# A change to a kernel

A Trainium2 kernel in raw Bass. Each change is traced through the code before it is run; then its result is given, and at the end why.

## The inputs

From the reference program:

~~~python
kernel_name = 'mk_flamingo_gated_d4_seqx_r8_c46f9c'
~~~

The reference program's inputs, by name, type and shape:

~~~text
x: float32 [8, 256, 128]
ctx_1024: float32 [8, 256, 128]
mask_BxS2_ik0: int32 [8, 256]
g_xattn: float32 [4]
g_ffn: float32 [4]
L0_xattn_Wq: float32 [128, 128]
L0_xattn_bq: float32 [128]
L0_xattn_Wk: float32 [128, 128]
L0_xattn_bk: float32 [128]
L0_xattn_Wv: float32 [128, 128]
L0_xattn_bv: float32 [128]
L0_xattn_Wo: float32 [128, 128]
L0_xattn_bo: float32 [128]
L0_ffn_base_w: float32 [128, 128]
L0_ffn_base_b: float32 [128]
L0_ffn_lora_A: float32 [8, 128, 16]
L0_ffn_lora_B: float32 [8, 16, 128]
L0_ffn_router_w: float32 [8, 128]
L0_ffn_router_b: float32 [8]
L1_xattn_Wq: float32 [128, 128]
L1_xattn_Wk: float32 [128, 128]
L1_xattn_Wv: float32 [128, 128]
L1_xattn_bv: float32 [128]
L1_xattn_Wo: float32 [128, 128]
L1_xattn_bo: float32 [128]
L1_ffn_router_w: float32 [64, 128]
L1_ffn_e_bias: float32 [64]
L1_ffn_Wg: float32 [64, 128, 64]
L1_ffn_Wu: float32 [64, 128, 64]
L1_ffn_Wd: float32 [64, 64, 128]
L1_ffn_SWg: float32 [128, 128]
L1_ffn_SWu: float32 [128, 128]
L1_ffn_SWd: float32 [128, 128]
L2_xattn_w_q: float32 [128, 128]
L2_xattn_w_k: float32 [128, 128]
L2_xattn_w_v: float32 [128, 128]
L2_xattn_w_o: float32 [128, 128]
L2_ffn_router_w: float32 [128, 14]
L2_ffn_w1: float32 [14, 128, 256]
L2_ffn_b1: float32 [14, 256]
L2_ffn_w2: float32 [14, 256, 128]
L2_ffn_b2: float32 [14, 128]
L3_xattn_Wq: float32 [128, 128]
L3_xattn_Wk: float32 [128, 128]
L3_xattn_Wv: float32 [128, 128]
L3_xattn_Wo: float32 [128, 128]
L3_xattn_bq: float32 [128]
L3_xattn_bk: float32 [128]
L3_xattn_bv: float32 [128]
L3_xattn_bo: float32 [128]
L3_ffn_q_w: float32 [128, 128]
L3_ffn_q_b: float32 [128]
L3_ffn_k_w: float32 [128, 64]
L3_ffn_k_b: float32 [64]
L3_ffn_v_w: float32 [128, 64]
L3_ffn_v_b: float32 [64]
L3_ffn_o_w: float32 [128, 128]
L3_ffn_o_b: float32 [128]
L3_ffn_router_w: float32 [128, 8]
L3_ffn_router_b: float32 [8]
L3_ffn_w1: float32 [8, 128, 256]
L3_ffn_b1: float32 [8, 256]
L3_ffn_w2: float32 [8, 256, 128]
L3_ffn_b2: float32 [8, 128]
~~~

## The kernel

This version passes the check below. Parts that the changes do not touch are left out, as marked.

~~~python
from contextlib import ExitStack
import concourse.bass as bass
from concourse import mybir
F32 = mybir.dt.float32
F16 = mybir.dt.float16
BF16 = mybir.dt.bfloat16
I32 = mybir.dt.int32
ACT = mybir.ActivationFunctionType
ALU = mybir.AluOpType
AX = mybir.AxisListType
P = 128
B, S, D = 8, 256, 128
T = B * S
NT = T // P
CH = 512
NC = T // CH
H, DH = 16, 8
EPS = 1e-5
BIG = float(2.0 ** 100)
# ... lines 20 to 26 left out
    dict(causal="incl", keymask=True, dk=8, dv=8, gate=0),
    dict(causal="strict", keymask=False, dk=8, dv=8, gate=1),
    dict(causal=None, keymask=True, dk=8, dv=8, gate=2),
    dict(causal="incl", keymask=False, dk=8, dv=8, gate=3),
    dict(causal=None, keymask=False, dk=4, dv=4, gate=None),
]
MOE = [
    dict(E=8, J=1, f=ACT.Identity),
    dict(E=64, J=32, f=ACT.Silu),
    dict(E=14, J=28, f=ACT.Gelu),
    dict(E=8, J=16, f=ACT.Gelu),
# ... lines 38 to 42 left out
W_OFF, n = {}, 0
for _l in range(5):
    for _k in "qkvo":
        W_OFF[_k, _l] = n
        n += D
for _k in ("base", "loraA", "loraB"):
    W_OFF[_k] = n
# ... lines 50 to 53 left out
W_N = n
C_OFF, n = {}, 0
for _l in range(5):
    for _k in "qk":
        C_OFF[_k, _l] = n
# ... lines 59 to 66 left out
C_N = C_OFF["zero"] + 4
R_OFF, n = {}, 0
for _l in range(5):
    for _k in "vo":
        R_OFF[_k, _l] = n
        n += D
for _k, _w in (("base", D), (("r", 0), 8), (("r", 3), 8), ("ebias", 64), ("g", 8)):
    R_OFF[_k] = n
    n += _w
R_N = n
# ... lines 77 to 82 stand in the diff
        def sb(name, shape, dt=F32):
            return ctx.enter_context(nc.sbuf_tensor(name, shape, dt))
        def sem(name):
            return ctx.enter_context(nc.semaphore(name))
        ps = ctx.enter_context(nc.psum_tensor("ps", [P, 8, CH], F32))
        x = sb("x", [P, NT * D])
        xn = sb("xn", [P, NT * D])
        xnT = sb("xnT", [P, T])
        ctxT = sb("ctxT", [P, T])
        ao = sb("ao", [P, T])
        xh = ao[:].bitcast(F16).rearrange("p (a t) -> p a t", a=2)
        wp = sb("wp", [P, W_N])
        wf = sb("wf", [P, WF])
        cols = sb("cols", [P, C_N])
        rows = sb("rows", [P, R_N])
        b2 = sb("b2", [28, 2, D])
        b2h = sb("b2h", [28, 2, 2, D], F16)
        ident = sb("ident", [P, P])
# ... lines 101 to 107 stand in the diff
        V = sb("V", [P, NT, H, VW])
        stats = sb("stats", [P, NT, 6])
        mom = sb("mom", [P, 6, NT])
        rstd = sb("rstd", [P, NT])
        neghalf = sb("neghalf", [P, NT])
        top = sb("top", [P, NT, 8])
        small = sb("small", [P, 4, NT, 8])
        coefT = sb("coefT", [P, T], F16)
        biasrow = coefT[0:H, :]
        Qs = sb("Qs", [P, 4, 4, S], F16)
        Ks = sb("Ks", [P, 4, 4, S], F16)
# ... lines 119 to 123 left out
        work = sb("work", [P, 5248])
# ... lines 125 to 133 left out
        hparts = work[:, 2048:4096].bitcast(F16).rearrange("p (r k c) -> p r k c", r=4, k=2)
        yT = work[:, 4096:4608]
        scrQ = nc.dram_tensor("scrQ", [4, 32, 4, T], F16, kind="Internal").ap()
        scrK = nc.dram_tensor("scrK", [4, 32, 4, T], F16, kind="Internal").ap()
        scrC = nc.dram_tensor("scrC", [64, T], F32, kind="Internal").ap()
        crows = xn[0:64, :].rearrange("p (c k) -> p c k", c=NC)
        cwide = Qs[:].rearrange("p b a t -> p (b a t)").bitcast(F32).rearrange("p (k c) -> p k c", k=4)
        wsem = [sem(f"experts_loaded{l}") for l in range(4)]
        s_coef = sem("coefs_written")
        crows_late = Ks[:].rearrange("p b a t -> p (b a t)").bitcast(F32)[0:64, :].rearrange("p (c k) -> p c k", c=NC)
# ... lines 144 to 149 stand in the diff
        for l in range(4):
# ... lines 151 to 156 stand in the diff
            else:
                expert_stage(nc, st, sem, l)
        with nc.Block() as block:
            @block.sync
            def _(sp):
                sp.dma_start(out.rearrange("b (t p) d -> p (b t) d", p=P),
                             x[:].rearrange("p (t d) -> p t d", d=D)).then_inc(s_out, 16)
                sp.wait_ge(s_out, 16)
class StageSemaphores:
    COUNT = 44
# ... lines 167 to 169 left out
        self.first = []
# ... lines 171 to 174 left out
    def next_stage(self):
        for s in self.open:
            self.nc.release_semaphore(s)
        last = range(self.first[self.turn], self.first[self.turn] + self.COUNT)
        self.open, self.used, self.turn = [], 0, 1 - self.turn
        return last
    def __call__(self, name):
        assert self.used < self.COUNT
        s = self.nc.alloc_semaphore(name=name, num=self.first[self.turn] + self.used)
# ... lines 184 to 186 left out
def bc(ap, shape):
    return ap.to_broadcast(shape)
def setup_stage(nc, st, dr, sem):
    ps, x, wp, cols, rows, b2 = (st[k] for k in ("ps", "x", "wp", "cols", "rows", "b2"))
    ao, ctxT, ident, work, xnT = st["ao"], st["ctxT"], st["ident"], st["work"], st["xnT"]
    maskrow, mask16 = work[0:1, 2048:4096].bitcast(I32), work[0:16, 4096:4224].bitcast(I32)
    keeprow = xnT[0:1, 0:1024].bitcast(BF16)
    ones = xnT[0:1, 1024:1088].bitcast(BF16)
    keep16 = xnT[0:16, 1088:1216]
    qrows, krows = st["sel"][0:32, 0:T], st["sel"][0:28, T:2 * T]
    s_in = sem("set_loaded")
    s_mask = sem("set_masks_loaded")
    s_keys = sem("set_key_masks_loaded")
    s_ctx, s_x = sem("set_ctx_loaded"), sem("set_x_loaded")
# ... lines 201 to 206 stand in the diff
        def _(sp):
            sp.dma_start(ao[:].rearrange("p (t d) -> p t d", d=D),
                         dr["ctx"].rearrange("b (t p) d -> p (b t) d", p=P)).then_inc(s_ctx, 16)
            sp.dma_start(ident[:], dr["ident"]).then_inc(s_ctx, 16)
            sp.dma_start(maskrow, dr["mask"].rearrange("b (o s) -> o (b s)", o=1)).then_inc(s_keys, 16)
# ... lines 212 to 217 stand in the diff
            sp.dma_start(b2[:], dr["b2"].rearrange("a e d -> e a d")).then_inc(s_in, 16)
            sp.wait_ge(s_qrows, 1)
            sp.wait_ge(s_krows, 1)
            for i in range(4):
                sp.dma_start(st["scrQ"][i, 24:32].rearrange("r a t -> (r a) t"), qrows).then_inc(st["s_const"], 16)
                sp.dma_start(st["scrK"][i, 25:32].rearrange("r a t -> (r a) t"), krows).then_inc(st["s_const"], 16)
        @block.tensor
        def _(pe):
            pe.wait_ge(s_ctx, 32)
            for c in range(NC):
                for k in range(4):
                    t = 4 * c + k
                    ins = pe.transpose(ps[:, c, k * P:(k + 1) * P], ao[:, t * D:(t + 1) * D], ident[:])
                ins.then_inc(s_t, 1)
            pe.wait_ge(s_kept, 2)
            for c in range(NC):
# ... lines 234 to 244 stand in the diff
            pool.wait_ge(s_var, 1)
            pool.tensor_tensor(st["rstd"][:], st["mom"][:, 5, :], st["neghalf"][:], ALU.pow)
        @block.scalar
        def _(act):
            for i in range(4):
                r = slice(32 * i, 32 * i + 32)
                for odd in range(2):
                    act.dma_start(st["maskf"][r, odd], dr["causal"].rearrange(
                        "(c r two) m k -> two r c m k", c=2, two=2)[odd]).then_inc(s_mask, 16)
                    act.dma_start(st["placef"][r, odd], dr["ident"].rearrange(
                        "(c r two) k -> two r c k", c=2, two=2)[odd]).then_inc(s_mask, 16)
            for c in range(NC):
                act.wait_ge(s_t, c + 1)
                act.copy(ctxT[:, c * CH:(c + 1) * CH], ps[:, c, :]).then_inc(s_copied, 1)
            for c in range(NC):
                act.wait_ge(s_spread, c + 1)
                act.copy(st["keep"][:, c * CH:(c + 1) * CH], ps[:, 4 + c, :])
            act.wait_ge(s_in, 64)
            act.activation(st["gate"][:], rows[:, R_OFF["g"]:R_OFF["g"] + 8], ACT.Tanh)
        @block.vector
        def _(dve):
# ... lines 266 to 268 left out
            dve.memset(st["sel"][0:4, 0:T], HALF).then_inc(s_qrows, 1)
# ... lines 270 to 279 left out
            dve.tensor_scalar(st["placef"][:, 1], st["placef"][:, 1], float(2.0 ** -40), None,
                              ALU.mult).then_inc(s_scaled, 1)
            dve.drain()
            for kind in range(3):
                dve.scalar_tensor_tensor(st["maskq"][:, :, kind, :], even[:, :, 2 - kind, :], 1.0 / BIG,
                                         odd[:, :, 2 - kind, :], ALU.mult, ALU.add)
            dve.wait_ge(s_x, 16)
            for c in range(NC):
                chunk_statistics(nc, st, dve, c)
# ... lines 289 to 294 stand in the diff
            dve.tensor_tensor(st["b2h"][:, 1], b2[:], st["b2h"][:, 0], ALU.subtract)
def chunk_statistics(nc, st, dve, c):
    for t in range(4 * c, 4 * c + 4):
        dve.bn_stats(st["stats"][:, t, :], st["x"][:, t * D:(t + 1) * D])
FIRST_TILES, LAST_TILES = slice(0, 12), slice(12, 16)
def variance(nc, st, dve, at, s_var):
    stats, mom = st["stats"], st["mom"]
# ... lines 302 to 310 left out
    dve.scalar_tensor_tensor(mom[:, 5, at], mom[:, 3, at], 0.25, mom[:, 2, at], ALU.mult, ALU.add).then_inc(s_var, 1)
def added_chunk(nc, st, dve, c, s_var):
    dve.drain()
    chunk_statistics(nc, st, dve, c)
    if c == NC - 2:
        variance(nc, st, dve, FIRST_TILES, s_var)
    if c == NC - 1:
        variance(nc, st, dve, LAST_TILES, s_var)
def inverse_deviation(st, pool, s_var):
    for n, at in enumerate((FIRST_TILES, LAST_TILES)):
        pool.wait_ge(s_var, n + 1)
        pool.tensor_tensor(st["rstd"][:, at], st["mom"][:, 5, at], st["neghalf"][:, at], ALU.pow)
def apply_norm(st, dve, c, s_xn):
    for t in range(4 * c, 4 * c + 4):
        tile = slice(t * D, (t + 1) * D)
        ins = dve.tensor_scalar(st["xn"][:, tile], st["x"][:, tile], st["mom"][:, 4, t:t + 1],
                                st["rstd"][:, t:t + 1], ALU.subtract, ALU.mult)
    ins.then_inc(s_xn, 1)
def turn_normed(st, pe, c, bank, s_xn, s_xt):
    pe.wait_ge(s_xn, c + 1)
    for k in range(4):
        t = 4 * c + k
        ins = pe.transpose(st["ps"][:, bank, k * P:(k + 1) * P], st["xn"][:, t * D:(t + 1) * D], st["ident"][:])
    ins.then_inc(s_xt, 1)
def copy_normed(st, act, c, bank, s_xt, s_xc):
    act.wait_ge(s_xt, c + 1)
    act.copy(st["xnT"][:, c * CH:(c + 1) * CH], st["ps"][:, bank, :]).then_inc(s_xc, 1)
# ... lines 338 to 341 left out
def load_experts(nc, st, sp, l, dr):
    for i, k in enumerate(("wg", "wu", "wd") if l == 1 else ("w1", "w2")):
        n = MOE[l]["cols"]
        sp.dma_start(st["wf"][:, i * n:(i + 1) * n], dr[f"L{l}_{k}"]).then_inc(st["wsem"][l], 16)
# ... lines 346 to 366 left out
PARTS = [("k", 0), ("k", 1), ("q", 0), ("k", 2), ("q", 1), ("k", 3), ("q", 2), ("q", 3)]
def attention_stage(nc, st, sem, a, dr):
    ended = sem.next_stage()
    own = a == 4
    att = ATT[a]
    causal, masked = att["causal"], att["keymask"]
    ps, wp, cols, rows, V, kf, parts, biasrow = (
        st[k] for k in ("ps", "wp", "cols", "rows", "V", "kf", "parts", "biasrow"))
    Qs, Ks, prob, ao, outT, rsum, xnT = (st[k] for k in ("Qs", "Ks", "prob", "ao", "outT", "rsum", "xnT"))
    maskq, place, bmax, mx, mxT, ident = (st[k] for k in ("maskq", "place", "bmax", "mx", "mxT", "ident"))
    x, wf, whi, keep = (st[k] for k in ("x", "wf", "whi", "keep"))
# ... lines 378 to 384 left out
    s_xn, s_xt, s_xc, s_var = (sem(f"p{a}_{k}") for k in ("xn", "xt", "xc", "var"))
    projected, high, low, low_masked, kept = (
        sem(f"p{a}_{k}") for k in ("projected", "high", "low", "low_masked", "kept"))
    written = [sem(f"p{a}_written{k}") for k in range(4)]
# ... lines 389 to 397 left out
    turned = sem(f"a{a}_turned")
    o_turned, o_copied, o_projected = (sem(f"o{a}_{k}") for k in ("turned", "copied", "projected"))
    layer, first_unit, cut, origin = SPLIT[a]
    wsem = st["wsem"][layer]
# ... lines 402 to 418 left out
    with nc.Block() as block:
        @block.tensor
        def _(pe):
            def project(p):
                kind, c = PARTS[p]
# ... lines 424 to 449 left out
            def row_piece(n, i, j):
                slot, at, r = where(n, i)
                bank = 2 * (ROWS_AT[n] % 2) + i
                M, q, k = ps[:, bank, :], Qs[r, slot, at, :], Ks[r, slot, at, :]
# ... lines 454 to 457 left out
                else:
                    c = j - 2
                    kind = maskq[r, c, 0:2, 64 * c:128] if causal == "strict" else \
# ... lines 461 to 465 left out
            def score_piece(m, i, j):
                slot, at, r = where(m, i)
                bank = 4 + (2 * m + i) % 3
                M, q, k = ps[:, bank, :], Qs[r, slot, at, :], Ks[r, slot, at, :]
# ... lines 470 to 615 left out
        def _(dve):
# ... lines 617 to 668 left out
            def add_output(c):
# ... lines 670 to 688 left out
                xc = x[:, c * CH:(c + 1) * CH]
                dve.scalar_tensor_tensor(xc, fresh, st["gate"][:, a:a + 1], xc, ALU.mult, ALU.add)
# ... lines 691 to 715 left out
        def _(pool):
            pool.sem_clear(ended)
            for p in range(len(PARTS)):
                if by_pool(p):
                    pool.wait_ge(high, p + 1)
                    pool.tensor_tensor(parts[:, p % 4, 1, :], kf[:, PARTS[p][1], :], parts[:, p % 4, 0, :],
                                       ALU.subtract).then_inc(low_masked, 1)
            wparts = wf[:].bitcast(F16).rearrange("p (c two) -> p two c", two=2)
            for u in range(NUNIT):
# ... lines 725 to 732 left out
                pool.tensor_scalar(to.rearrange("p a q i -> p a i q"),
                                   bm[:, :, 0:2].rearrange("p (a i) q -> p a i q", a=2), 1.0 / HALF, None,
                                   ALU.mult).then_inc(max_ready, 1)
                if u < first_unit:
                    continue
                if u == first_unit:
                    pool.wait_ge(wsem, 16 * MOE[layer]["mats"])
                at = slice(origin + cut * (u - first_unit),
                           min(origin + cut * (u - first_unit + 1), MOE[layer]["mats"] * MOE[layer]["cols"]))
                part = whi[:, 0:at.stop - at.start]
# ... lines 743 to 751 left out
        def _(sp):
            def write(p):
                kind, c = PARTS[p]
                scr, groups = {"k": (st["scrK"], (0, 2, 1)), "q": (st["scrQ"], (0, 1, 2))}[kind]
                tokens = slice(c * CH, (c + 1) * CH)
                for n, g in enumerate(groups):
# ... lines 758 to 761 left out
                    sp.dma_start(scr[:, 8 * g:8 * g + 8, :, tokens].rearrange("i d a t -> (d a) i t"),
                                 parts[:, p % 4, n // 2, :]).then_inc(written[p % 4], 16)
            def load(b):
                for kind in "kq":
                    p = PARTS.index((kind, b // 2))
                    sp.wait_ge(written[p % 4], 48 * (p // 4 + 1))
# ... lines 768 to 781 left out
            write(6)
            load(3)
            write(7)
            def maxima(u):
                sp.wait_ge(max_turned, u + 1)
                b, half = u // 2, u % 2
                rows_of = Qs[25:128:32, b % 4, 2 * half:2 * half + 2, :].rearrange("i a (c b r) -> i b (a c) r", c=2, b=4)
                for k in range(4):
# ... lines 790 to 797 stand in the diff
                    b = (n - 19) // 8 + 4
                    for i in range(2):
                        sp.wait_ge(scored[i], 8 * (b - 3))
                    load(b)
            maxima(NUNIT - 1)
            for k in range(2):
                sp.wait_ge(max_in[k], 64 * (NUNIT // 2))
def route_stage(nc, st, sem, l, dr):
    ended = sem.next_stage()
    ps, xnT, wp, rows, rt, top, small, coef = (
        st[k] for k in ("ps", "xnT", "wp", "rows", "rt", "top", "small", "coef"))
    E = MOE[l]["E"]
    own = l == 3
    s_xn, s_xt, s_xc = (sem(f"r{l}_{k}") for k in ("xn", "xt", "xc"))
    s_l, s_d, s_a, s_c, s_t = (sem(f"r{l}_{k}") for k in ("logits", "shifted", "exps", "coefs", "turned"))
    lg = ps[:, 0:2, :].rearrange("p b c -> p (b c)")[:, 0:NT * E].rearrange("p (t e) -> p t e", e=E)
    A, Bf, Cf, Df = (rt[:, i, :, 0:E] for i in range(4))
    xh = st["xh"]
    s_xh = sem(f"r{l}_x_first")
    s_copied = sem(f"r{l}_rows_copied")
    s_rows = sem(f"r{l}_rows_turned")
    crows = st["crows"] if l == 1 else st["crows_late"]
    def wide(v, e=E):
        return bc(v.rearrange("p (t o) -> p t o", o=1), [P, NT, e])
    with nc.Block() as block:
        @block.sync
        def _(sp):
            if l >= 1:
                for c in range(NC):
                    sp.wait_ge(s_copied, c + 1)
                    sp.dma_start(st["scrC"][0:E, c * CH:(c + 1) * CH], crows[0:E, c, :]).then_inc(st["s_coef"], 16)
        @block.tensor
        def _(pe):
            if not own:
                for c in range(NC):
                    turn_normed(st, pe, c, 4 + c, s_xn, s_xt)
            for t in range(NT):
                if not own and t % 4 == 0:
                    pe.wait_ge(s_xc, t // 4 + 1)
                ins = pe.matmul(lg[:, t, :], xnT[:, t * P:(t + 1) * P], wp[:, W_OFF["r", l]:W_OFF["r", l] + E],
                                start=True, stop=True)
            ins.then_inc(s_l, 1)
            pe.wait_ge(s_c, 1)
            if l >= 1:
                for t in range(NT):
                    ins = pe.transpose(ps[0:E, 4 + t // 4, t % 4 * P:(t % 4 + 1) * P], Bf[:, t, :], st["ident"][:])
                    if t % 4 == 3:
                        ins.then_inc(s_rows, 1)
            if l == 1:
                return
            turned = ps[:, 2:4, :].rearrange("p b c -> p (b c)").bitcast(F16)
            for t in range(NT):
                ins = pe.transpose(turned[0:2 * E, t * P:(t + 1) * P], coef[:, t, 0:2 * E], st["identh"][:])
            ins.then_inc(s_t, 1)
        @block.gpsimd
        def _(pool):
            pool.sem_clear(ended)
            if l > 0:
                for c in range(NC):
                    pool.wait_ge(s_xh, c + 1)
                    sl = slice(c * CH, (c + 1) * CH)
                    pool.tensor_tensor(xh[:, 1, sl], xnT[:, sl], xh[:, 0, sl], ALU.subtract)
        @block.scalar
        def _(act):
# ... lines 862 to 864 left out
            if l > 0:
                for c in range(NC):
                    if not own:
                        act.wait_ge(s_xc, c + 1)
# ... lines 869 to 882 left out
            turned = ps[:, 2:4, :].rearrange("p b c -> p (b c)").bitcast(F16)
            act.copy(st["coefT"][0:2 * E, :], turned[0:2 * E, :])
        @block.vector
        def _(dve):
# ... lines 887 to 937 left out
            else:
# ... lines 939 to 947 left out
                dve.tensor_tensor(Bf, A, wide(top[:, :, 0]), ALU.subtract).then_inc(s_d, 1)
# ... lines 949 to 962 left out
            if l != 2:
# ... lines 964 to 971 left out
                dve.tensor_scalar(s1, s1, scale, None, ALU.mult)
                dve.drain()
                dve.tensor_tensor(Bf, Bf, wide(s1), ALU.mult)
                dve.drain()
            if l == 1:
                dve.sem_inc(s_c, 1)
                return
# ... lines 979 to 984 stand in the diff
    E = MOE[0]["E"]
    up, acted, weighed, down = (sem(f"e0_{k}") for k in ("up", "copied", "weighed", "down"))
    s_var = sem("e0_var")
    GB, CB, YB = 0, 2, 4
    g = st["gate"][:, 4:5]
    base, down_w, up_w = (wp[:, W_OFF[k]:W_OFF[k] + D] for k in ("base", "loraB", "loraA"))
    with nc.Block() as block:
        @block.gpsimd
        def _(pool):
            pool.sem_clear(ended)
            inverse_deviation(st, pool, s_var)
        @block.tensor
        def _(pe):
# ... lines 998 to 1004 stand in the diff
                pe.matmul(ps[:, CB + c % 2, :], sel[0:2 * E, SEL_OFF[0]:SEL_OFF[0] + P], coefT[0:2 * E, chunk],
                          start=True, stop=True).then_inc(up, 1)
            do_up(0)
            for c in range(NC):
                if c + 1 < NC:
                    do_up(c + 1)
                for k in range(4):
# ... lines 1012 to 1017 left out
                ins.then_inc(down, 1)
        @block.scalar
        def _(act):
            for c in range(NC):
                if c >= 2:
                    act.wait_ge(weighed, c - 1)
                act.wait_ge(up, c + 1)
                act.copy(hid[:, c % 2, 0, :], ps[:, GB + c % 2, :]).then_inc(acted, 1)
        @block.vector
        def _(dve):
            x3 = x[:].rearrange("p (t d) -> p t d", d=D)
            bias = st["rows"][:, R_OFF["base"]:R_OFF["base"] + D].rearrange("p (o d) -> p o d", o=1)
            dve.scalar_tensor_tensor(x3, bc(bias, [P, NT, D]), g, x3, ALU.mult, ALU.add)
            def weigh(c):
                dve.wait_ge(acted, c + 1)
                if c >= 2:
                    dve.wait_ge(down, c - 1)
                dve.tensor_tensor(hid[:, c % 2, 1, :], hid[:, c % 2, 0, :], ps[:, CB + c % 2, :],
                                  ALU.mult).then_inc(weighed, 1)
            def add(c):
                dve.wait_ge(down, c + 1)
                xc = x[:, c * CH:(c + 1) * CH]
# ... lines 1040 to 1048 left out
def expert_stage(nc, st, sem, l):
    ended = sem.next_stage()
    ps, x, xn, xh, wf, cols, hid, hparts, yT, sel, coefT, b2h = (
        st[k] for k in ("ps", "x", "xn", "xh", "wf", "cols", "hid", "hparts", "yT", "sel", "coefT", "b2h"))
    m_ = MOE[l]
    E, f, N, per = m_["E"], m_["f"], m_["blocks"], 1 if l == 1 else 2
# ... lines 1055 to 1057 left out
    up, acted, weighed, first, second, down = (
        sem(f"e{l}_{k}") for k in ("up", "activated", "weighed", "first_part", "second_part", "down"))
    copied, turned, added, s_var = (sem(f"e{l}_{k}") for k in ("y_copied", "y_turned", "y_added", "var"))
    GB, UB, CB, YB = 0, 2, 4, 6
# ... lines 1062 to 1066 left out
    wparts = wf[:].bitcast(F16).rearrange("p (c two) -> p two c", two=2)
    PRODUCTS = ((0, 0), (0, 1), (1, 0))
# ... lines 1069 to 1074 left out
    def weight_parts(which, part, j):
        return wparts[:, part, bass.ds(j * P + which * N * P, P)]
    def steps(c, eng, body):
        for s in range(lead):
            body(s, s)
        with eng.Fori(0, (N - lead) // TURNS) as it:
            for k in range(TURNS):
                body(it * TURNS + (lead + k), lead + k)
    with nc.Block() as block:
        @block.sync
        def _(sp):
            sp.wait_ge(st["s_coef"], 16 * NC * l)
            if not gated:
                for q in range(NC * E):
                    if q >= 4:
                        sp.wait_ge(weighed, 2 * q - 4)
                    sp.dma_start(cwide[:, q % 4, :], scrC[q % E, q // E * CH:(q // E + 1) * CH].partition_broadcast(
                        P)).then_inc(coefs_in[q % 4], 16)
                return
            for c in range(NC):
                for j in range(N - 1):
                    if 32 * c + j >= 4:
                        sp.wait_ge(weighed, 2 + N * c + j - 2 if j >= 4 else 2 + N * c - 3 + j)
                    for half in range(2):
                        sp.dma_start(cwide[64 * half:64 * half + 64, j % 4, :],
                                     scrC[2 * j + half, c * CH:(c + 1) * CH].partition_broadcast(64)).then_inc(
                                         coefs_in[j % 4], 16)
        @block.gpsimd
        def _(pool):
            pool.sem_clear(ended)
            pool.sem_inc(second, 2)
            def split(c, s, r):
                m = N * c
                pool.wait_ge(first, s + (m + 1))
                pool.tensor_tensor(hparts[:, (m + r) % 4, 1, :], weighted(m + r),
                                   hparts[:, (m + r) % 4, 0, :], ALU.subtract).then_inc(second, 1)
            for c in range(NC):
                steps(c, pool, lambda s, r: split(c, s, r))
            if l < 3:
                inverse_deviation(st, pool, s_var)
        @block.tensor
        def _(pe):
            pe.sem_inc(down, 4)
# ... lines 1118 to 1122 left out
            def do_up(c, s, r):
                m = N * c
                pe.wait_ge(weighed, s + (m + 1))
                if gated:
                    product(ps[:, UB + (m + r) % 2, :], 1, s, c)
                ins = product(ps[:, GB + (m + r) % 2, :], 0, s, c)
                ins.then_inc(up, 1)
            def do_down(c, s, r, opens, closes):
                m = N * c
                pe.wait_ge(second, s + (m + 3))
                for i, (wpart, hpart) in enumerate(PRODUCTS):
                    ins = pe.matmul(ps[:, YB + c % 2, :], weight_parts(m_["mats"] - 1, wpart, s),
                                    hparts[:, (m + r) % 4, hpart, :], start=(opens and i == 0),
                                    stop=(closes and i == 2))
                ins.then_inc(down, 1)
            def turn(c):
                pe.wait_ge(copied, c + 1)
# ... lines 1140 to 1142 left out
                ins.then_inc(turned, 1)
# ... lines 1144 to 1165 left out
        def _(act):
            def activate(c, s, r):
# ... lines 1168 to 1170 left out
                bias = 0.0 if l < 2 else cols[:, bass.ds(s + C_OFF["b1", l], 1)]
                act.activation(act_out(m + r), ps[:, GB + (m + r) % 2, :], f,
                               bias=bias).then_inc(acted, 1)
# ... lines 1174 to 1178 left out
            def copy_output(c):
                if c > 0:
                    act.wait_ge(turned, c)
                act.wait_ge(down, N * (c + 1) + 4)
                act.copy(yT, ps[:, YB + c % 2, :]).then_inc(copied, 1)
# ... lines 1184 to 1194 left out
        def _(dve):
# ... lines 1196 to 1217 left out
            def add(c):
                dve.wait_ge(turned, c + 1)
                xc = x[:, c * CH:(c + 1) * CH]
# ... lines 1221 to 1229 left out
def kernel(**inputs):
# ... lines 1231 to 1236 left out
    def pad_heads(w):
        return np.concatenate([w.reshape(w.shape[0], H, 4), np.zeros((w.shape[0], H, 4), np.float32)],
                              axis=2).reshape(w.shape[0], H * DH)
# ... lines 1240 to 1244 left out
    bias = [{k: a[f"L0_xattn_b{k}"][None] for k in "qkvo"},
# ... lines 1246 to 1256 left out
    cols = []
# ... lines 1258 to 1271 left out
    sel = np.zeros((P, SEL_N), np.float16)
    for l in range(4):
        E = MOE[l]["E"]
# ... lines 1275 to 1283 left out
    causal = np.stack([np.where(m > 0, 0.0, -BIG).astype(np.float32) for m in (low, strict, strict0)], axis=1)
# ... lines 1285 to 1288 left out
    b2 = np.zeros((2, 28, D), np.float32)
# ... lines 1290 to 1304 left out
    dr = {k: nc.dram_tensor(f"in_{k}", v.shape, mybir.dt.from_np(v.dtype), kind="ExternalInput").ap()
          for k, v in arrays.items()}
# ... lines 1307 to 1310 left out
~~~

## The check

Each version is built for the chip and then run in the instruction-level simulator with its race detector on. The run must end, and the outputs must be finite and agree with the reference within bounds. A version can fail by a data race, a semaphore race, a deadlock, NaN or inf, wrong values, a read of memory that it has not written, or a refusal by the build. The simulator fills memory that was never written with NaN and refuses most reads of bytes that still belong to an earlier tile.

## Change 1, to the kernel above

~~~diff
--- before.py
+++ after.py
@@ -77,6 +77,9 @@
 SEL_OFF = {0: 0, 1: 128, 2: 128 + 32 * 128, 3: 128 + 32 * 128 + 14 * 128}
 SEL_N = 128 * (1 + 32 + 14 + 8)
 WF = 3 * 33 * 128
+TILES = NT + 13
+SLOTS = TILES * P
+GROUPS = (TILES + 3) // 4
 SPLIT = {0: (1, 7, 528, 0), 1: (1, 0, 495, 9 * 528), 2: (2, 5, 652, 0), 3: (3, 8, 256, 0), 4: (3, 0, 128, 8 * 256)}
 def build(nc, dr, out):
     with ExitStack() as ctx:
@@ -101,7 +104,12 @@
         identh = sb("identh", [P, P], F16)
         maskq = sb("maskq", [P, 2, 3, P], BF16)
         place = sb("place", [P, 2, P], BF16)
-        sel = sb("sel", [P, SEL_N], F16)
+        sel = sb("sel", [P, 2 * T], F16)
+        before = sb("before", [P, P], F16)
+        ones16 = sb("ones16", [P, P], F16)
+        count = sb("count", [P, 32])
+        tri = sb("tri", [P, 14, 14])
+        zeros = sb("zeros", [P, P])
         keep = sb("keep", [P, T], BF16)
         qkeep = sb("qkeep", [P, NT])
         gate = sb("gate", [P, 8])
@@ -144,6 +152,9 @@
         weighted_ring = Ks[:].rearrange("p b a t -> p (b a t)").bitcast(F32).rearrange("p (k c) -> p k c", k=4)
         s_out = sem("s_out")
         s_const = sem("fixed_rows_written")
+        s_zero = sem("slots_zeroed")
+        scrX = nc.dram_tensor("scrX", [SLOTS, D], F32, kind="Internal").ap()
+        scrY = nc.dram_tensor("scrY", [SLOTS, D], F32, kind="Internal").ap()
         st = dict(locals())
         sem = StageSemaphores(nc)
         setup_stage(nc, st, dr, sem)
@@ -151,6 +162,9 @@
             attention_stage(nc, st, sem, l, dr)
             if l == 3:
                 attention_stage(nc, st, sem, 4, dr)
+            if l == 2:
+                sorted_stage(nc, st, sem, dr)
+                continue
             route_stage(nc, st, sem, l, dr)
             if l == 0:
                 adapter_stage(nc, st, sem)
@@ -201,6 +215,7 @@
     s_t, s_copied = sem("set_transposed"), sem("set_ctx_copied")
     s_scaled, s_var = sem("set_places_scaled"), sem("set_var")
     s_qrows, s_krows = sem("set_q_rows"), sem("set_k_rows")
+    s_strict, s_u = sem("set_strict_loaded"), sem("set_strict_turned")
     s_kept, s_spread, s_q = sem("set_keep_rows"), sem("set_keep_spread"), sem("set_q_mask_turned")
     with nc.Block() as block:
         @block.sync
@@ -212,6 +227,7 @@
             sp.dma_start(mask16, dr["mask"].rearrange("b (t p) -> (b t) p", p=P)).then_inc(s_keys, 16)
             sp.dma_start(x[:].rearrange("p (t d) -> p t d", d=D),
                          dr["x"].rearrange("b (t p) d -> p (b t) d", p=P)).then_inc(s_x, 16)
+            sp.dma_start(work[:, 4224:4352], dr["causal"][:, 1, :]).then_inc(s_strict, 16)
             sp.dma_start(wp[:], dr["wpack"]).then_inc(s_in, 16)
             sp.dma_start(cols[:], dr["cols"]).then_inc(s_in, 16)
             sp.dma_start(rows[:], dr["rows"].partition_broadcast(P)).then_inc(s_in, 16)
@@ -234,11 +250,22 @@
                 pe.matmul(ps[:, 4 + c, :], ones, keeprow[:, c * CH:(c + 1) * CH], start=True, stop=True).then_inc(s_spread, 1)
             pe.wait_ge(s_copied, 1)
             pe.transpose(ps[:, 0, 0:NT], keep16, ident[0:16, 0:16]).then_inc(s_q, 1)
+            pe.wait_ge(s_copied, 2)
+            pe.wait_ge(s_strict, 16)
+            pe.transpose(ps[:, 1, 0:P], work[:, 4224:4352], ident[:]).then_inc(s_u, 1)
         @block.gpsimd
         def _(pool):
             pool.memset(krows, -HALF).then_inc(s_krows, 1)
             pool.memset(st["mx"][:], 0.0)
             pool.memset(st["V"][:], 1.0)
+            pool.memset(st["zeros"][:], 0.0)
+            pool.memset(st["ones16"][:], 1.0)
+            pool.memset(st["tri"][:], 0.0)
+            for j in range(TILES):
+                pool.memset(st["count"][:, j:j + 1], float(j))
+            pool.drain()
+            for e in range(14):
+                pool.memset(st["tri"][:, e, 0:e + 1], 1.0)
             pool.wait_ge(s_mask, 256)
             pool.wait_ge(s_scaled, 1)
             pool.tensor_tensor(st["place"][:], st["placef"][:, 0], st["placef"][:, 1], ALU.add)
@@ -289,6 +316,8 @@
             variance(nc, st, dve, slice(0, NT), s_var)
             dve.wait_ge(s_q, 1)
             dve.tensor_copy(st["qkeep"][:], ps[:, 0, 0:NT])
+            dve.wait_ge(s_u, 1)
+            dve.tensor_scalar(st["before"][:], ps[:, 1, 0:P], 0.0, None, ALU.is_equal)
             dve.wait_ge(s_in, 64)
             dve.tensor_copy(st["b2h"][:, 0], b2[:])
             dve.drain()
@@ -790,8 +819,10 @@
                     sp.dma_start(rows_of[:, k], mxT[32 * k:32 * k + 4, u % 2]).then_inc(max_in[u % 2], 16)
             for n in range(NPAIR + 2):
                 if a == 0 and n == 56:
-                    for first, last in ((0, SEL_OFF[1]), (SEL_OFF[2], SEL_N)):
-                        sp.dma_start(st["sel"][:, first:last], dr["sel"][:, first:last]).then_inc(st["wsem"][0], 16)
+                    sp.dma_start(st["sel"][:, 0:P], dr["sel"][:, 0:P]).then_inc(st["wsem"][0], 16)
+                    sp.dma_start(st["scrX"].rearrange("(j p) d -> p j d", p=P),
+                                 st["zeros"][:].rearrange("p (o d) -> p o d", o=1).to_broadcast([P, TILES, D])).then_inc(
+                                     st["s_zero"], 16)
                 if n >= 6 and n % 4 == 2:
                     maxima((n - 6) // 4)
                 if n >= 19 and n % 8 == 3 and (n - 19) // 8 + 4 < B:
@@ -979,6 +1010,266 @@
             dve.tensor_copy(coef[:, :, 0:E], Bf)
             dve.drain()
             dve.tensor_tensor(coef[:, :, E:2 * E], Bf, coef[:, :, 0:E], ALU.subtract).then_inc(s_c, 1)
+def sorted_stage(nc, st, sem, dr):
+    ended = sem.next_stage()
+    l, E, N = 2, 14, 28
+    ps, x, xn, xnT, wp, cols, work, top, small = (
+        st[k] for k in ("ps", "x", "xn", "xnT", "wp", "cols", "work", "top", "small"))
+    sel, Qs, Ks, scrX, scrY = (st[k] for k in ("sel", "Qs", "Ks", "scrX", "scrY"))
+    s_xn, s_xt, s_xc, s_var = (sem(f"m_{k}") for k in ("xn", "xt", "xc", "var"))
+    logits, picked, ranked, placed, numbered = (
+        sem(f"m_{k}") for k in ("logits", "picked", "ranked", "placed", "numbered"))
+    shifted, exps, b2_in, b2_split = (sem(f"m_{k}") for k in ("shifted", "exps", "b2_loaded", "b2_split"))
+    scattered, written = sem("m_scattered"), sem("m_written")
+    gathered = [sem(f"m_gathered{c}") for c in range(NC)]
+    sorted_in = [sem(f"m_sorted_in{g}") for g in range(GROUPS)]
+    turned, first, second = (sem(f"m_{k}") for k in ("sorted_turned", "sorted_first", "sorted_second"))
+    up, acted, split, down, copied = (sem(f"m_{k}") for k in ("up", "activated", "hidden_split", "down", "y_copied"))
+    def part(at, n):
+        return work[:, at:at + n]
+    A, Bx, Dm, t1 = (part(at, NT * E).rearrange("p (t e) -> p t e", e=E) for at in (0, 256, 512, 768))
+    cmp = part(1024, E * 16).rearrange("p (e k) -> p e k", k=16)
+    trit = part(1280, E * E).rearrange("p (e k) -> p e k", k=E)
+    cmp2 = work[0:1, 1536:1536 + TILES * E].rearrange("p (j e) -> p j e", e=E)
+    h32 = part(2048, 768).rearrange("p (r c) -> p r c", r=3)
+    hparts = part(2816, 768).bitcast(F16).rearrange("p (r k c) -> p r k c", r=3, k=2)
+    M = part(3584, 112).bitcast(F16).rearrange("p (t e) -> p t e", e=E)
+    share, tiles, ends, start = (part(at, E) for at in (3712, 3728, 3744, 3760))
+    posf, total, coefg = (part(at, NT) for at in (3776, 3824, 3808))
+    pos = part(3792, NT).bitcast(mybir.dt.uint32)
+    owner = work[0:1, 3904:3904 + TILES]
+    at256 = work[0:1, 3840:3840 + TILES].bitcast(I32)
+    at2 = work[0:1, 3872:3872 + TILES].bitcast(I32)
+    ys = part(4096, 1024).rearrange("p (k c) -> p k c", k=2)
+    only = small[:, 3, :, :]
+    xhi, xlo = (q[:].rearrange("p b a t -> p (b a t)") for q in (Qs, Ks))
+    b2row = Ks[:].rearrange("p b a t -> p (b a t)").bitcast(F32)[0:1, 0:E * D]
+    b2w = sel[0:1, 0:2 * E * D].rearrange("p (e k d) -> p e k d", e=E, k=2)
+    b2flat = sel[0:1, 0:2 * E * D]
+    lg = ps[:, 0, 0:NT * E].rearrange("p (t e) -> p t e", e=E)
+    rank = ps[:, 1, 0:(NT + 1) * E].rearrange("p (t e) -> p t e", e=E)
+    wparts = st["wf"][:].bitcast(F16).rearrange("p (c two) -> p two c", two=2)
+    PRODUCTS = ((0, 0), (0, 1), (1, 0))
+    LAGT = 2
+    HB, YB = 2, 5
+    g = st["gate"][:, 4 + l:5 + l]
+    def in_group(gr):
+        return min(4, TILES - 4 * gr)
+    def sorted32(gr):
+        at = (xnT if gr < 4 else st["ao"])[:, gr % 4 * CH:gr % 4 * CH + in_group(gr) * D]
+        return at
+    def wide(v, e):
+        return bc(v.rearrange("p (t o) -> p t o", o=1), [P, v.shape[1], e])
+    with nc.Block() as block:
+        @block.tensor
+        def _(pe):
+            for c in range(NC):
+                turn_normed(st, pe, c, 4 + c, s_xn, s_xt)
+            for t in range(NT):
+                if t % 4 == 0:
+                    pe.wait_ge(s_xc, t // 4 + 1)
+                ins = pe.matmul(lg[:, t, :], xnT[:, t * P:(t + 1) * P], wp[:, W_OFF["r", l]:W_OFF["r", l] + E],
+                                start=True, stop=True)
+            ins.then_inc(logits, 1)
+            pe.wait_ge(picked, 1)
+            pe.matmul(rank[:, 0:NT, :], st["before"][:], M, start=True, stop=False)
+            pe.matmul(rank[:, NT, :], st["ones16"][:], M[:, 0, :], start=False, stop=False)
+            for t in range(NT):
+                last = NT if t == 0 else NT + 1
+                ins = pe.matmul(rank[:, t + 1:last, :], st["ones16"][:],
+                                bc(M[:, t:t + 1, :], [P, last - t - 1, E]), start=False, stop=(t == NT - 1))
+            ins.then_inc(ranked, 1)
+            pe.wait_ge(numbered, 1)
+            expert = [pe.value_load(at256[:, j:j + 1], min_val=0, max_val=13 * 256) for j in range(TILES)]
+            def turn_sorted(gr):
+                pe.wait_ge(sorted_in[gr], 16)
+                if gr == 0:
+                    pe.wait_ge(placed, 1)
+                if gr >= 2:
+                    pe.wait_ge(second, gr - 1)
+                at = sorted32(gr)
+                for k in range(in_group(gr)):
+                    ins = pe.transpose(ps[:, gr % 2, k * P:(k + 1) * P], at[:, k * P:(k + 1) * P], st["ident"][:])
+                ins.then_inc(turned, 1)
+            def do_up(j):
+                if j % 4 == 0:
+                    pe.wait_ge(second, j // 4 + 1)
+                if j >= 3:
+                    pe.wait_ge(acted, 2 * (j - 2))
+                for b in range(2):
+                    for i, (wpart, xpart) in enumerate(PRODUCTS):
+                        ins = pe.matmul(ps[:, HB + j % 3, b * P:(b + 1) * P],
+                                        wparts[:, wpart, bass.ds(expert[j] + b * P, P)],
+                                        (xhi, xlo)[xpart][:, j * P:(j + 1) * P], start=(i == 0), stop=(i == 2))
+                ins.then_inc(up, 1)
+            def do_down(j):
+                if j == 0:
+                    pe.wait_ge(b2_split, 1)
+                pe.wait_ge(split, j + 1)
+                if j % 4 == 0 and j >= 8:
+                    pe.wait_ge(copied, j // 4 - 1)
+                y = ps[:, YB + j // 4 % 2, j % 4 * P:(j % 4 + 1) * P]
+                for k in range(2):
+                    pe.matmul(y, st["ones16"][0:1, :], b2flat[:, bass.ds(expert[j] + k * D, D)], start=(k == 0),
+                              stop=False)
+                for b in range(2):
+                    for i, (wpart, hpart) in enumerate(PRODUCTS):
+                        ins = pe.matmul(y, hparts[:, j % 3, hpart, b * P:(b + 1) * P],
+                                        wparts[:, wpart, bass.ds(expert[j] + (N * P + b * P), P)], start=False,
+                                        stop=(b == 1 and i == 2))
+                ins.then_inc(down, 1)
+            turn_sorted(0)
+            for j in range(TILES + LAGT):
+                if j % 4 == 1 and j // 4 + 1 < GROUPS:
+                    turn_sorted(j // 4 + 1)
+                if j < TILES:
+                    do_up(j)
+                if j >= LAGT:
+                    do_down(j - LAGT)
+        @block.scalar
+        def _(act):
+            for c in range(NC):
+                copy_normed(st, act, c, 4 + c, s_xt, s_xc)
+            act.wait_ge(shifted, 1)
+            act.activation(Bx, Bx, ACT.Exp).then_inc(exps, 1)
+            act.wait_ge(numbered, 1)
+            bias_at = [act.value_load(at2[:, j:j + 1], min_val=0, max_val=26) for j in range(TILES)]
+            def first_parts(gr):
+                act.wait_ge(turned, gr + 1)
+                n = in_group(gr) * P
+                act.copy(xhi[:, gr * CH:gr * CH + n], ps[:, gr % 2, 0:n]).then_inc(first, 1)
+            def copy_output(gr):
+                act.wait_ge(down, min(4 * gr + 4, TILES))
+                if gr >= 2:
+                    act.wait_ge(written, 16 * (gr - 1))
+                n = in_group(gr) * P
+                act.copy(ys[:, gr % 2, 0:n], ps[:, YB + gr % 2, 0:n]).then_inc(copied, 1)
+            first_parts(0)
+            for j in range(TILES):
+                if j % 4 == 1 and j // 4 + 1 < GROUPS:
+                    first_parts(j // 4 + 1)
+                act.wait_ge(up, j + 1)
+                if j >= 3:
+                    act.wait_ge(split, j - 2)
+                for b in range(2):
+                    act.activation(h32[:, j % 3, b * P:(b + 1) * P], ps[:, HB + j % 3, b * P:(b + 1) * P], ACT.Gelu,
+                                   bias=cols[:, bass.ds(bias_at[j] + (C_OFF["b1", 2] + b), 1)]).then_inc(acted, 1)
+                if j % 4 == 3 and j >= 7:
+                    copy_output(j // 4 - 1)
+            copy_output(GROUPS - 2)
+            copy_output(GROUPS - 1)
+        @block.vector
+        def _(dve):
+            for c in range(NC):
+                apply_norm(st, dve, c, s_xn)
+            dve.memset(only, BIG)
+            dve.wait_ge(logits, 1)
+            dve.tensor_copy(A, lg)
+            dve.drain()
+            for t in range(NT):
+                dve.max(top[:, t, :], A[:, t, :])
+            dve.drain()
+            dve.tensor_copy(only[:, :, 0], top[:, :, 0])
+            dve.tensor_tensor(Bx, A, wide(top[:, :, 0], E), ALU.subtract).then_inc(shifted, 1)
+            dve.drain()
+            for t in range(NT):
+                dve.match_replace(Dm[:, t, :], only[:, t, :], A[:, t, :], -BIG)
+            dve.drain()
+            dve.tensor_scalar(M, Dm, -BIG / 2, None, ALU.is_le).then_inc(picked, 1)
+            dve.wait_ge(ranked, 1)
+            dve.tensor_scalar(share, rank[:, NT, :], 1.0 / P, None, ALU.mult)
+            dve.drain()
+            dve.tensor_tensor(cmp, bc(share.rearrange("p (e o) -> p e o", o=1), [P, E, 16]),
+                              bc(st["count"][:, 0:16].rearrange("p (o k) -> p o k", o=1), [P, E, 16]), ALU.is_gt)
+            dve.drain()
+            dve.tensor_reduce(tiles, cmp, AX.X, ALU.add)
+            dve.drain()
+            dve.tensor_tensor(trit, st["tri"][:], bc(tiles.rearrange("p (o k) -> p o k", o=1), [P, E, E]), ALU.mult)
+            dve.drain()
+            dve.tensor_reduce(ends, trit, AX.X, ALU.add)
+            dve.drain()
+            dve.tensor_tensor(start, ends, tiles, ALU.subtract)
+            dve.drain()
+            dve.tensor_scalar(start, start, float(P), None, ALU.mult)
+            dve.drain()
+            dve.tensor_tensor(t1, rank[:, 0:NT, :], bc(start.rearrange("p (o e) -> p o e", o=1), [P, NT, E]), ALU.add)
+            dve.drain()
+            dve.tensor_tensor(t1, t1, M, ALU.mult)
+            dve.drain()
+            dve.tensor_reduce(posf, t1, AX.X, ALU.add)
+            dve.drain()
+            dve.tensor_copy(pos, posf).then_inc(placed, 1)
+            dve.tensor_tensor(cmp2, bc(ends[0:1].rearrange("p (o e) -> p o e", o=1), [1, TILES, E]),
+                              bc(st["count"][0:1, 0:TILES].rearrange("p (j o) -> p j o", o=1), [1, TILES, E]), ALU.is_le)
+            dve.drain()
+            dve.tensor_reduce(owner, cmp2, AX.X, ALU.add)
+            dve.drain()
+            dve.tensor_scalar(owner, owner, 13.0, None, ALU.min)
+            dve.drain()
+            dve.tensor_scalar(at256, owner, 256.0, None, ALU.mult)
+            dve.tensor_scalar(at2, owner, 2.0, None, ALU.mult).then_inc(numbered, 1)
+            dve.wait_ge(exps, 1)
+            dve.tensor_reduce(total, Bx, AX.X, ALU.add)
+            dve.drain()
+            dve.reciprocal(coefg, total)
+            dve.drain()
+            dve.tensor_scalar(coefg, coefg, g, None, ALU.mult)
+            def second_parts(gr):
+                dve.wait_ge(first, gr + 1)
+                n = in_group(gr) * P
+                dve.tensor_tensor(xlo[:, gr * CH:gr * CH + n], ps[:, gr % 2, 0:n], xhi[:, gr * CH:gr * CH + n],
+                                  ALU.subtract).then_inc(second, 1)
+            dve.wait_ge(b2_split, 1)
+            second_parts(0)
+            for j in range(TILES):
+                if j % 4 == 1 and j // 4 + 1 < GROUPS:
+                    second_parts(j // 4 + 1)
+                dve.wait_ge(acted, 2 * j + 2)
+                if j >= 3:
+                    dve.wait_ge(down, j - 2)
+                dve.tensor_copy(hparts[:, j % 3, 0, :], h32[:, j % 3, :])
+                dve.drain()
+                dve.tensor_tensor(hparts[:, j % 3, 1, :], h32[:, j % 3, :], hparts[:, j % 3, 0, :],
+                                  ALU.subtract).then_inc(split, 1)
+            for c in range(NC):
+                dve.wait_ge(gathered[c], 64)
+                for t in range(4 * c, 4 * c + 4):
+                    tile = slice(t * D, (t + 1) * D)
+                    dve.scalar_tensor_tensor(x[:, tile], xn[:, tile], coefg[:, t:t + 1], x[:, tile], ALU.mult, ALU.add)
+                added_chunk(nc, st, dve, c, s_var)
+        @block.gpsimd
+        def _(pool):
+            pool.sem_clear(ended)
+            pool.wait_ge(b2_in, 16)
+            row = b2row.rearrange("p (e d) -> p e d", e=E)
+            pool.tensor_copy(b2w[:, :, 0, :], row)
+            pool.drain()
+            pool.tensor_tensor(b2w[:, :, 1, :], row, b2w[:, :, 0, :], ALU.subtract).then_inc(b2_split, 1)
+            pool.wait_ge(st["s_zero"], 16)
+            pool.wait_ge(placed, 1)
+            for t in range(NT):
+                pool.indirect_dma_start(scrX, bass.IndirectOffsetOnAxis(ap=pos[:, t:t + 1], axis=0),
+                                        xn[:, t * D:(t + 1) * D], None).then_inc(scattered, 16)
+            pool.wait_ge(written, 16 * GROUPS)
+            for t in range(NT):
+                pool.indirect_dma_start(xn[:, t * D:(t + 1) * D], None, scrY,
+                                        bass.IndirectOffsetOnAxis(ap=pos[:, t:t + 1], axis=0)).then_inc(gathered[t // 4], 16)
+            inverse_deviation(st, pool, s_var)
+        @block.sync
+        def _(sp):
+            sp.dma_start(b2row.rearrange("p (e d) -> p e d", e=E),
+                         dr["b2"][0:1, 0:E, :]).then_inc(b2_in, 16)
+            sp.wait_ge(scattered, 16 * NT)
+            for gr in range(GROUPS):
+                n = in_group(gr)
+                sp.dma_start(sorted32(gr).rearrange("p (k d) -> p k d", d=D),
+                             scrX[4 * gr * P:(4 * gr + n) * P, :].rearrange("(k p) d -> p k d", p=P)).then_inc(
+                                 sorted_in[gr], 16)
+            for gr in range(GROUPS):
+                n = in_group(gr)
+                sp.wait_ge(copied, gr + 1)
+                sp.dma_start(scrY[4 * gr * P:(4 * gr + n) * P, :].rearrange("(k p) d -> p k d", p=P),
+                             ys[:, gr % 2, 0:n * P].rearrange("p (k d) -> p k d", d=D)).then_inc(written, 16)
 def adapter_stage(nc, st, sem):
     ended = sem.next_stage()
     ps, x, xnT, wp, hid, sel, coefT = (st[k] for k in ("ps", "x", "xnT", "wp", "hid", "sel", "coefT"))
@@ -998,7 +1289,7 @@
             def do_up(c):
                 chunk = slice(c * CH, (c + 1) * CH)
                 if c == 0:
-                    pe.wait_ge(st["wsem"][0], 32)
+                    pe.wait_ge(st["wsem"][0], 16)
                 if c >= 2:
                     pe.wait_ge(weighed, c - 1)
                 pe.matmul(ps[:, GB + c % 2, :], up_w, xnT[:, chunk], start=True, stop=True)
~~~

### Trace

1. Hunks in order.
- Constants: TILES = 29, SLOTS = 3712, GROUPS = 8.
- `sel` shrinks to [P, 4096] fp16. `before`, `ones16`, `count`, `tri`, `zeros` are new.
- New DRAM `scrX`, `scrY` and semaphore `s_zero`.
- Layer 2 calls `sorted_stage` and `continue`s past `route_stage` and `expert_stage`.
- Setup: `s_strict`, `s_u`; a load into `work[:, 4224:4352]`; a transpose into bank 1; Pool memsets; `before` built by DVE.
- Attention 0, n == 56: `sel[:, 0:P]` is loaded and `scrX` is zeroed. `wsem[0]` now gets 16, and the adapter waits for 16.
- `sorted_stage` is new: banks 0 to 6, `work`, `xnT`, `ao`, `xn`, `Qs`, `Ks`, `sel`, 35 semaphores.

2. Space. `sel` falls from 55 * 128 * 2 = 14080 to 8192 bytes, a saving of 5888. The new tensors take 256 + 256 + 128 + 784 + 512 = 1936. The total shrinks. Stage semaphores: 4 + 5 + 4 + 2 + 4 + 8 + 3 + 5 = 35, below `COUNT = 44`.

3. Setup. Does the new transpose meet ACT in bank 1? `pe.wait_ge(s_copied, 2)` follows ACT's copy of bank 1, and DVE reads after `s_u`. The load at 4224 starts where `mask16` ends (4096:4224). The views on lines 125 to 133 are left out, so `maskf` and `placef` cannot be placed exactly. `krows` ends at 2T = 4096, inside the new `sel`. `tri` is zeroed, drained, then filled, and `zeros` is written before any attention block.

4. Work layout. A 0:224, Bx 256:480, Dm 512:736, t1 768:992, cmp 1024:1248, trit 1280:1476, cmp2 1536:1942. Then h32 2048:2816, hparts 2816:3584, M 3584:3696, small vectors up to 3840, at256 3840:3869, at2 3872:3901, owner 3904:3933, ys 4096:5120. All are disjoint and inside 5248.

5. Routing. `rank` uses 17 * 14 = 238 columns of bank 1. The first matmul starts with the flag and clears the bank's bits, so column group 16 is overwritten first and then accumulated. t = 0 adds to 1..15, t = 1 adds to 2..16, and t = 15 adds to 16 only. Group 16 therefore holds the full total M0 + ... + M15. At most 16 tiles belong to one expert, and `count[:, 0:16]` covers that. Total tiles are at most 16 + 13 = 29. Chained DVE operations have drains between them.

6. Scatter. Pool waits `s_zero` 16 and `placed` 1, then issues 16 scatters. SP waits 256, the full total, so no mixture of increments can satisfy it early. Positions are unique by rank. The sorted loads overwrite `xnT`, whose logits reads ended before `placed`. Each group has its own `sorted_in[gr]`.

7. Tile loop, PE. j = 0: group 0 is turned in bank 0 after `placed`, so `lg` and `rank` are finished. gr = 2 waits `second` 1, so DVE is done with bank 0. `do_up(3)` waits `acted` 2, so bank 2 is free. `do_down(8)` returns to bank 5 after `copied` 1, which ACT gives at j = 7 after `down` 4. j = 28: `do_up` waits `second` 8 and `acted` 52. This section does not cycle. `b2row` lies in Ks beneath `xlo`, and DVE's `wait_ge(b2_split, 1)` protects it. `b2w` needs 3584 columns of 4096.

8. Output ring. `ys` has two slots. SP does `sp.wait_ge(copied, gr + 1)` and starts a write with `.then_inc(written, 16)`, all on one semaphore, with no wait for earlier writes. ACT does `act.wait_ge(written, 16 * (gr - 1))` before reusing a slot. At gr = 2, does 16 prove that write 0 landed? ACT has already finished `copy_output(0)` and `copy_output(1)`, so `copied` is 2 and SP may have issued both write 0 and write 1 before ACT reaches the wait. The 16 needed can be a mixture of both writes' engine increments.

9. Does queue order rescue that? Under "DMA: Bandwidth & Descriptors" the Trainium skill states that HWDGE completion is not FIFO per issuing engine, and that two DMAs in flight on one semaphore let the later one fill the earlier one's count. Nothing in the code orders write 1's issue after write 0's completion. The same holds at gr = 5 (wait 64, writes 3 and 4 both possibly open) and gr = 7 (wait 96, writes 5 and 6). In ACT's loop four tiles of work separate copies in time, but time is not an ordering edge. The neighbouring rings use `coefs_in[q % 4]`, `written[p % 4]` and `max_in[u % 2]`, one semaphore per slot. Here there is a semaphore race, with possible overwriting of `ys[:, 0]` still being read.

10. Gather. `written` 128 is the full total. `gathered[c]` reaches 64 from exactly four DMAs, and DVE waits 64. This part closes. `inverse_deviation` follows `added_chunk` increments as elsewhere.

11. Removed calls. `route_stage(…, 2)` carried four increments of `s_coef`, 64 in all. Expert stage 3 still does `sp.wait_ge(st["s_coef"], 16 * NC * l)`, which is 192. Layer 1 gives 64, layer 3 gives 64, and the sum is 128. `sorted_stage` adds none. SP of expert stage 3 would wait for ever, then so would everything that needs `coefs_in`. On the printed lines this is a certain hang, but in layer 3, after the sorted stage has run.

12. Remaining. `sel[:, 0:P]` supplies the adapter's `SEL_OFF[0]` window, and its wait of 16 matches. Twenty-nine `value_load`s on PE and on ACT use many registers; the Trainium skill does not say how many exist.

13. Weighing. Two faults stand: the shared `written` semaphore in layer 2, and the `s_coef` shortfall of 64 in layer 3. The hang is certain if execution reaches it. The unordered `written` increments are also part of the code on every schedule, and a detector that follows ordering meets them at the gr = 2 wait, a whole layer earlier. The forecast is a semaphore race first, with the hang as the close alternative if the detector treats writes of one queue as ordered.

Verdict before the run: it fails with a semaphore race (chance of passing: 2 in 100).

### Result

The version failed with a semaphore race.

~~~text
SemaphoreRace: Activation (I-14396) waits for semaphore $122 m_written >= 16, which can be met by SP (I-15064) (incremented it to 16) and also by SP (I-15066) (incremented it to 32): on hardware the wait may pass after either.
~~~

## Trying a fix

Steps 8 and 9: Activation I-14396 waits for `m_written` >= 16, and SP's I-15064 and I-15066 can both feed it. Each `ys` slot needs its own semaphore, as in the neighbouring rings. Step 11's shortfall, 192 awaited against 128 given on `s_coef`, is mended too.

~~~diff
--- before.py
+++ after.py
@@ -1021,5 +1021,6 @@
         sem(f"m_{k}") for k in ("logits", "picked", "ranked", "placed", "numbered"))
     shifted, exps, b2_in, b2_split = (sem(f"m_{k}") for k in ("shifted", "exps", "b2_loaded", "b2_split"))
-    scattered, written = sem("m_scattered"), sem("m_written")
+    scattered = sem("m_scattered")
+    written = [sem(f"m_written{k}") for k in range(2)]
     gathered = [sem(f"m_gathered{c}") for c in range(NC)]
     sorted_in = [sem(f"m_sorted_in{g}") for g in range(GROUPS)]
@@ -1142,5 +1143,5 @@
                 act.wait_ge(down, min(4 * gr + 4, TILES))
                 if gr >= 2:
-                    act.wait_ge(written, 16 * (gr - 1))
+                    act.wait_ge(written[gr % 2], 16 * (gr // 2))
                 n = in_group(gr) * P
                 act.copy(ys[:, gr % 2, 0:n], ps[:, YB + gr % 2, 0:n]).then_inc(copied, 1)
@@ -1251,5 +1252,6 @@
                 pool.indirect_dma_start(scrX, bass.IndirectOffsetOnAxis(ap=pos[:, t:t + 1], axis=0),
                                         xn[:, t * D:(t + 1) * D], None).then_inc(scattered, 16)
-            pool.wait_ge(written, 16 * GROUPS)
+            for k in range(2):
+                pool.wait_ge(written[k], 16 * (GROUPS // 2))
             for t in range(NT):
                 pool.indirect_dma_start(xn[:, t * D:(t + 1) * D], None, scrY,
@@ -1270,5 +1272,5 @@
                 sp.wait_ge(copied, gr + 1)
                 sp.dma_start(scrY[4 * gr * P:(4 * gr + n) * P, :].rearrange("(k p) d -> p k d", p=P),
-                             ys[:, gr % 2, 0:n * P].rearrange("p (k d) -> p k d", d=D)).then_inc(written, 16)
+                             ys[:, gr % 2, 0:n * P].rearrange("p (k d) -> p k d", d=D)).then_inc(written[gr % 2], 16)
 def adapter_stage(nc, st, sem):
     ended = sem.next_stage()
@@ -1375,5 +1377,5 @@
         @block.sync
         def _(sp):
-            sp.wait_ge(st["s_coef"], 16 * NC * l)
+            sp.wait_ge(st["s_coef"], 16 * NC * ((l + 1) // 2))
             if not gated:
                 for q in range(NC * E):
~~~

ACT's wait at group `gr` now counts exactly the earlier writes of its slot, and the slot's next write follows `copied`, hence that wait. Pool's two waits of 64 cover all eight writes. The stage holds 36 semaphores against `COUNT = 44`. Expert stages 1 and 3 wait for 64 and 128, which the routes supply. The remaining risk is a fault in the sorted stage's values or in left-out lines that the race hid. Chance of passing: 80 in 100.

The patched version stopped with an error in the simulator.

~~~text
RuntimeError: Attempt to update semaphore #124 p4_bias_written but it's being used by a software dma
~~~

### A second try, on top of the first

The run shows that the first fault is gone: sorting ran past the `written` waits, and another fault now shows. The message says that #124 still belongs to a software DMA when `p4_bias_written` is to be updated. `m_written` was #122 as the fifteenth stage semaphore, so the patched stage holds `scattered` at #121, the two `written` at #122 and #123, and `gathered` at #124 to #127. Pool's indirect DMAs raise `scattered` and `gathered`. `next_stage` alternates two ranges, so attention stage 4 receives the sorted stage's numbers, two stages later. The clear by attention stage 3's Pool, `pool.sem_clear(ended)`, did not release #124. The change set this off by taking these five from `sem`. They need numbers that no stage reuses; reordering inside a range would leave them shared.

~~~diff
--- before.py
+++ after.py
@@ -154,4 +154,6 @@
         s_const = sem("fixed_rows_written")
         s_zero = sem("slots_zeroed")
+        s_scattered = sem("rows_scattered")
+        s_gathered = [sem(f"rows_gathered{c}") for c in range(NC)]
         scrX = nc.dram_tensor("scrX", [SLOTS, D], F32, kind="Internal").ap()
         scrY = nc.dram_tensor("scrY", [SLOTS, D], F32, kind="Internal").ap()
@@ -1021,7 +1023,7 @@
         sem(f"m_{k}") for k in ("logits", "picked", "ranked", "placed", "numbered"))
     shifted, exps, b2_in, b2_split = (sem(f"m_{k}") for k in ("shifted", "exps", "b2_loaded", "b2_split"))
-    scattered = sem("m_scattered")
+    scattered = st["s_scattered"]
     written = [sem(f"m_written{k}") for k in range(2)]
-    gathered = [sem(f"m_gathered{c}") for c in range(NC)]
+    gathered = st["s_gathered"]
     sorted_in = [sem(f"m_sorted_in{g}") for g in range(GROUPS)]
     turned, first, second = (sem(f"m_{k}") for k in ("sorted_turned", "sorted_first", "sorted_second"))
~~~

The five semaphores that software DMAs raise now live for the whole kernel, each used once from zero to its full 256 or 64, so no stage update can meet them. The sorted stage falls to 31 of `COUNT = 44`. Five fixed numbers are added beside the two ranges of 44, and likely still fit, though the range setup is left out. The rest of layer 3, with its mended `s_coef` wait, and the final values remain unrun. Chance of passing: 83 in 100.

The patched version passed the check.

The pass confirms that the per-slot waits, the `s_coef` total and the five kernel-wide semaphores hold together in the simulator; the patched version was not run on a chip. The patch cures both reported faults, keeps the sorted stage and its overlaps, and costs five fixed numbers. No run tested the `s_coef` hunk alone, nor the move of `scattered` apart from that of `gathered`. That all the semaphores fit leaned on the left-out range setup.

## Why change 1 failed

The deciding rule for the first fault is in the Trainium skill's "DMA: Bandwidth & Descriptors": a DMA's 16 arrives as separate engine increments, and two DMAs in flight on one semaphore can fill each other's count. A chip could be harmed too: `ys[:, 0]` could be overwritten while write 0 still reads it (not run). With one semaphore per slot, write 2 cannot join the count early, since it needs `copied` 3, which follows ACT's wait.

The second reported fault has another rule, as far as the second message shows it: the simulator refused an update of `p4_bias_written` because its number had been used by a software DMA, even though the stage's clear came between. The line that makes this update is left out, and no run shows what a chip would do with the reused number. Before the change, no printed line issued a DMA from Pool, so on the printed lines the indirect DMAs brought the first software users into the alternating ranges.

The trace in hindsight. The forecast was right. Steps 8 and 9 decided it, and the message names the gr = 2 wait they described. The other fault that the trace found, step 11's `s_coef` shortfall, was mended together with the first, so no run shows that hang. The patched version ends with the wait at 128, the total that layers 1 and 3 give.

The trace missed a third fault. Its step 2 counted the stage's semaphores against `COUNT`, but did not follow their numbers into attention stage 4, where one that an indirect DMA had raised came back. The first try's run brought this to light.

Step 1 lists banks 0 to 6 for the sorted stage, but `turn_normed(nc, st, pe, c, 4 + c, s_xn, s_xt)` fills bank 7 as well at c = 3; neither reported fault turns on it. Step 3 left the placing of `maskf` and `placef` to omitted lines, and step 12 left the register count open. The simulator pass shows that the build accepts the `value_load`s.

To carry over. When a change adds a two-slot buffer drained by DMAs, check whether a wait for one slot's DMA can be filled by the next slot's increments on the same semaphore. When a stage is replaced, recount every kernel-wide semaphore total that its removed increments fed. When a change adds DMAs issued from Pool, check which later stages reuse their semaphore numbers, and not only how many semaphores the stage takes.
